# A change to a kernel

A Trainium2 kernel in raw Bass. Each change is traced through the code before it is run; then its result is given, and at the end why.

## The inputs

The reference program's inputs, by name, type and shape:

~~~text
x: float32 [16, 224, 512]
ctx_768: float32 [16, 750, 384]
L0_xattn_Wq: float32 [512, 512]
L0_xattn_bq: float32 [512]
L0_xattn_Wk: float32 [512, 384]
L0_xattn_bk: float32 [512]
L0_xattn_Wv: float32 [512, 384]
L0_xattn_bv: float32 [512]
L0_xattn_Wo: float32 [512, 512]
L0_xattn_bo: float32 [512]
L0_ffn_w1: float32 [8, 512, 256]
L0_ffn_b1: float32 [8, 256]
L0_ffn_w2: float32 [8, 256, 512]
L0_ffn_b2: float32 [8, 512]
L0_ffn_centroids: float32 [8, 512]
L0_ffn_w_route: float32 [8, 512]
~~~

## The kernel

This version passes the check below. Parts that the changes do not touch are left out, as marked.

~~~python
from contextlib import ExitStack
import concourse.bass as bass
from concourse import mybir
F32 = mybir.dt.float32
F32R = mybir.dt.float32r
ALU = mybir.AluOpType
ACT = mybir.ActivationFunctionType
AX = mybir.AxisListType
P = 128
B, NQ, D = 16, 224, 512
NKV, C = 750, 384
H, HD = 16, 32
SCALE = 1.0 / float(HD) ** 0.5
EPS = 1e-5
DC, CC = D // P, C // P
QT, QP = 2, NQ // 2
KT, KP = 6, NKV // 6
GH = 4
NG = H // GH
# ... lines 20 to 26 left out
RSQRT_STEPS = 12
SCRATCH = {}
def rsqrt(dve, done, before, src, eps, guard, v, y, tmp, first=0, last=RSQRT_STEPS):
# ... lines 30 to 47 left out
GROUPS = B * NG
SB, MB = 2, GH + 1
OS = 5
CONSTS = 5
# ... lines 52 to 55 left out
LAST = 5
LN_STEPS, Y_STEPS, LATE_STEPS = 8, 16, RSQRT_STEPS + 4
LATE = B - 1
E, DE = 8, 256
TT = B * QT
NORM_EPS2 = 1e-24
# ... lines 62 to 69 left out
DVE_LOW = W_PIECES - PE_LOW
ACT_EARLY = E + 3
XG, YO = 6, 4
CHUNK = 8
CHUNKS = TT // CHUNK
HALF_TOKENS = B * NQ // 2
WIDE = D + 4
MASKED = -1e30
# ... lines 78 to 85 stand in the diff
                      ("den", g - 1, 4), ("K1", g + 2, 0), ("V5", b, 1), ("Q", g + 3, 4), ("X2", g + 1, None),
                      ("lgs", b - 2, 1), ("mT", g + 1, 3), ("lg", b - 2, 4)]
        elif t == 1:
            order += [("X0", g + 1, None), ("K0", g + 2, 4), ("X1", g + 1, None), ("xT0", b + 1, 4),
                      ("K1", g + 2, 1), ("den", g - 1, 0), ("O0", b - 1, 4), ("X2", g + 1, None),
                      ("O1", b - 1, 4), ("xT1", b + 1, 0), ("mT", g + 1, 2), ("X0", g + 2, None)]
# ... lines 92 to 117 left out
def expert_phase(nc, x1_d, w1, b1, w2, b2, centroids, w_route, ident_d, gates_dram, out):
    x, ctxT, wqT, bq, wkT, bk, wvT, bv, woT, bo, ident, x1 = SCRATCH["attention"]
    with ExitStack() as es:
        start = -(-nc.sbuf_base // 32) * 32
        es.enter_context(nc.sbuf_tensor("arena", [P, (nc.sbuf_top - start) // 4 - 8], F32))
        def region(at):
            here = [at]
            def take(name, shape, dt=F32):
                offset, size = here[0], 2 if dt == F16 else 4
                for n in shape[1:]:
                    size *= n
                here[0] += -(-size // 32) * 32
                return nc.alloc_sbuf_tensor_at(name, shape, dt, offset=offset)
            return take, here
        def sem(name):
            return es.enter_context(nc.semaphore(name))
        rows = nc.dram_tensor("rows_d", (2 * DUMP + YO, WIDE), F32, kind="Internal").ap()
        sb, here = region(start)
        wk_h, wk_l = sb("wk_h", [P, CC, D], F32R), sb("wk_l", [P, CC, D], F32R)
        wv_h, wv_l = sb("wv_h", [P, CC, D], F32R), sb("wv_l", [P, CC, D], F32R)
        wq_h, wq_l = sb("wq_h", [P, DC, D], F32R), sb("wq_l", [P, DC, D], F32R)
        ctx_r = sb("ctx_r", [P, CC, NKV])
        ctx_h, ctx_l = sb("ctx_h", [P, CC, NKV], F32R), sb("ctx_l", [P, CC, NKV], F32R)
# ... lines 141 to 150 left out
        pr = sb("pr", [P, 2, GH, 2, NQ])
        v01 = sb("v01", [P, KT, 2 * P])
        v23 = sb("v23", [P, 2, KT, 2 * P])
        psum_p = sb("psum_p", [P, 2, GH, NQ])
        after_sums = here[0]
        mneg = sb("mneg", [GH * QT, QP], F32R)
        here[0] = after_sums + 864
# ... lines 158 to 163 stand in the diff
        x_res = sb("x_res", [P, QT, D])
        y_T = sb("y_T", [P, DC, NQ])
        o_s = sb("o_s", [P, NQ])
        rw = sb("rw", [P, DC, HD])
        here[0] = zone_end = max(here[0], zone_c + 4 * E * D + 2 * (2 * TT * P + TT * LC))
        bq_s, bk_s, bv_s = sb("bq_s", [P, NG]), sb("bk_s", [P, NG]), sb("bv_s", [P, NG])
        id_s = sb("id_s", [P, P])
        lgs = sb("lgs", [P, TT, E])
        ones, mx = sb("ones", [P, HD]), sb("mx", [P, GH * QT])
        mx_parts = sb("mx_parts", [P, GH, QT, 2])
# ... lines 174 to 177 left out
        square, length = sb("square", [P, QT]), sb("length", [P, QT])
        rw_sum, rw_sums, pull = sb("rw_sum", [2 * E, 1]), sb("rw_sums", [P, 2 * E]), sb("pull", [P, 2 * E])
# ... lines 180 to 185 stand in the diff
        b1_s, lane = in_a("b1_s", [P, 2 * E]), in_a("lane", [P, 1])
        iota, token, upper_half = in_a("iota", [P, P]), in_a("token", [P, TT]), in_a("upper_half", [P, TT])
        token16 = in_a("token16", [P, TT], F16)
        assert end_a[0] <= last_at
# ... lines 190 to 194 left out
        low, high = in_a("low", [P, 2, TT], F16), in_a("high", [P, 2, TT], F16)
# ... lines 196 to 240 left out
        in_m, end_m = region(xTs_at + 2 * CHUNKS * P * CHUNK)
        minus_one = in_m("minus_one", [P, P], F32R)
        assert end_h[0] <= zone_end
        S = es.enter_context(nc.psum_tensor("S", [P, SB, 512], F32))
        O = es.enter_context(nc.psum_tensor("O", [P, 512], F32))
        M = es.enter_context(nc.psum_tensor("M", [P, MB, 512], F32))
        w_in = [sem(f"w_in_{n}") for n in "kqvo"]
# ... lines 248 to 253 stand in the diff
        x_in, res_in, x1_out, xn_out = sem("x_in"), sem("res_in"), sem("x1_out"), sem("xn_out")
        last_in = sem("last_in")
        r_in, cent_ss, newton_c, cent_done = sem("r_in"), sem("cent_ss"), sem("newton_c"), sem("cent_done")
# ... lines 257 to 292 left out
        xnv = rows[0:2 * DUMP, 0:D].rearrange("(b t p i) d -> b i p t d", t=QT, p=QP, i=2)
        x1v = out.rearrange("(b t p) d -> b p t d", t=QT, p=QP)
        ctxv = ctxT.rearrange("b (c p) n -> b c p n", p=P)
        raw_k = pr[:].rearrange("p a b c n -> p (a b c n)")[:, 0:CC * D]
        raw_q = pr[:].rearrange("p a b c n -> p (a b c n)")[:, CC * D:CC * D + DC * D]
# ... lines 298 to 304 stand in the diff
                return v01[:, :, P * t:P * (t + 1)]
            return v23[:, par, :, P * (t - 2):P * (t - 1)]
        def bank_of(kind, n):
            return M[:, UNITS[kind, n][0], :]
        def wait_full(eng, kind, n):
            bank, count, _ = UNITS[kind, n]
            eng.wait_ge(misc_full[bank], count + 1)
        def wait_free(eng, kind, n):
            bank, count, _ = UNITS[kind, n]
# ... lines 314 to 324 stand in the diff
            return Y_STEPS * min(b, LATE) + LATE_STEPS * max(0, b - LATE)
        def shifted(b):
# ... lines 327 to 337 left out
        with nc.Block() as block:
            @block.sync
            def _(sp):
                def load_w(n, dst, src):
                    sp.dma_start(dst.rearrange("p (c n) -> p c n", n=D),
# ... lines 343 to 349 stand in the diff
                        wait_full(sp, "xT1", b - 1)
                    sp.dma_start(x_ln[0:QP, :, :], xv[b]).then_inc(x_in, 16)
                def load_res(b):
                    if b == B - 1:
                        wait_full(sp, "xT1", b)
# ... lines 355 to 360 left out
                def load_next_x(b):
                    if b < B:
                        load_x(b)
# ... lines 364 to 366 left out
                def load_next_ctx(b):
                    if b < B:
                        for c in range(CC):
                            load_ctx(b, c)
# ... lines 371 to 382 left out
                def stack_q(g):
                    if not 0 <= g < GROUPS:
                        return
                    i = g % 2
                    sp.wait_ge(qh_done, g + 1)
                    wait_free(sp, "Q", g)
                    if g >= 2:
                        sp.wait_ge(s_full, 12 * (g - 1))
                    for row, src in ((0, qh_s), (HD, qh_s), (2 * HD, ql_s)):
                        sp.dma_start(qst[row:row + HD, i, :, :].bitcast(F32),
                                     src[:, i, :].bitcast(F32)).then_inc(qst_in[i], 16)
                def stack_k_high(g):
                    if not 0 <= g < GROUPS:
                        return
                    i = g % 2
                    sp.wait_ge(kh_done, 2 * (g + 1))
                    if g >= 2:
                        sp.wait_ge(s_full, 12 * (g - 1))
                    for row in (0, 2 * HD):
                        for j in range(GH):
                            sp.dma_start(kst[row:row + HD, i, j, :].bitcast(F32),
                                         kh_s[HD * j:HD * (j + 1), i, :].bitcast(F32)).then_inc(kst_in[i], 16)
                def stack_k_low(g):
                    if not 0 <= g < GROUPS:
                        return
                    i = g % 2
                    wait_free(sp, "K0", g)
                    wait_free(sp, "K1", g)
                    if g >= 2:
                        sp.wait_ge(s_full, 12 * (g - 1))
                    for j in range(GH):
                        sp.dma_start(kst[HD:2 * HD, i, j, :].bitcast(F32),
                                     kl_s[HD * j:HD * (j + 1), i, :].bitcast(F32)).then_inc(kst_in[i], 16)
                def spread_q(g):
                    if not 0 <= g < GROUPS:
                        return
                    i = g % 2
                    sp.wait_ge(qh_done, g + 1)
                    if g >= 2:
                        sp.wait_ge(x_full, XU * (g - 1))
                    for j in range(GH):
                        sp.dma_start(q_own[HD * j:HD * (j + 1), i, :].bitcast(F32),
                                     qh_s[j:P:GH, i, :].bitcast(F32)).then_inc(own_in[i], 16)
                def put_max(g):
                    if not 0 <= g < GROUPS:
                        return
                    wait_free(sp, "mT", g)
                    sp.dma_start(qst[ONES_ROW:ONES_ROW + 1, g % 2, :, :].bitcast(F32),
                                 mneg[:, :].bitcast(F32)).then_inc(m_in, 16)
# ... lines 432 to 435 left out
                for dst, src in ((id_s[:, :], ident), (bq_s[:, :], bq), (bv_s[:, :], bv),
                                 (bo_s[:, :], bo.partition_broadcast(P))):
                    sp.dma_start(dst, src).then_inc(c_in, 16)
                for j in range(GH):
                    sp.dma_start(bk_s[HD * j:HD * (j + 1), :], bk[j:P:GH, :]).then_inc(c_in, 16)
                for dst, src in ((rc[0:E, :], centroids), (rc[E:2 * E, :], w_route)):
# ... lines 442 to 448 stand in the diff
                        src, _, lo = pieces[n]
                        sp.dma_start(lo.bitcast(F32), src).then_inc(ew_in[n], 16)
# ... lines 451 to 480 left out
                def third(g, b):
# ... lines 482 to 487 left out
                    spread_q(g + 2)
                    put_max(g + 1)
                def fourth(g, b):
                    stack_k_low(g + 1)
                    spread_q(g + 2)
                    load_next_x(b + 2)
                    stack_q(g + 1)
# ... lines 495 to 501 stand in the diff
                wait_full(sp, "O1", B - 1)
                sp.dma_start(b2_all[:, :, :], b2.rearrange("(a e) n -> a e n", a=1).broadcast_to([P, E, D])
# ... lines 504 to 517 left out
            def _(pool):
                def ctx_lo_part(b, c):
                    pool.wait_ge(ctx_hi, CC * b + c + 1)
                    if b:
                        wait_full(pool, "V5", b - 1)
                    pool.tensor_tensor(out=ctx_l[:, c, :], in0=ctx_r[:, c, :], in1=ctx_h[:, c, :],
                                       op=ALU.subtract).then_inc(ctx_lo, 1)
# ... lines 525 to 573 left out
                def y_rsqrt(b):
# ... lines 575 to 590 left out
                    pool.tensor_scalar(tmp, tmp, -0.5, 1.5, ALU.mult, ALU.add).then_inc(newton2, 1)
# ... lines 592 to 602 left out
                    pool.tensor_scalar(sq, sq, float(D), NORM_EPS2, ALU.mult, ALU.max).then_inc(newton2, 1)
# ... lines 604 to 610 left out
                    pool.tensor_scalar(tmp, tmp, -0.5, 1.5, ALU.mult, ALU.add).then_inc(newton2, 1)
                    pool.wait_ge(newton2, n + 15)
                    pool.tensor_tensor(out=ln, in0=ln, in1=tmp, op=ALU.mult).then_inc(newton2, 1)
                pool.memset(power[:, :], -0.5).then_inc(cleared, 1)
                pool.wait_ge(cleared, 1)
# ... lines 616 to 623 stand in the diff
                    wait_full(pool, "K1", GROUPS - 1)
                    pool.iota(iota[:, :], [[1, P]], base=0, channel_multiplier=0,
# ... lines 626 to 694 left out
                def add_rows(i):
# ... lines 696 to 698 left out
                    pool.indirect_dma_start(out=out[:, :],
                                            out_offset=bass.IndirectOffsetOnAxis(ap=table_t[:, i:i + 1], axis=0),
                                            in_=y_out[:, i % YO, :], in_offset=None, bounds_check=DUMP - 1,
                                            oob_is_err=False, compute_op=ALU.add).then_inc(added[i % YO], 16)
# ... lines 703 to 716 left out
                    add_rows(i)
            @block.scalar
# ... lines 719 to 725 stand in the diff
                        wait_full(act, "K1", NG * b - 1)
                        wait_full(act, "V5", b - 1)
                    act.activation(ctx_h[:, c, :], ctx_r[:, c, :], ACT.Copy).then_inc(ctx_hi, 1)
                def ctx_high(b):
                    if b < B:
                        for c in range(CC):
                            ctx_hi_part(b, c)
                def ln_apply(b):
# ... lines 734 to 736 left out
                    for qt in range(QT):
                        act.activation(x_ln[0:QP, qt, :], x_ln[0:QP, qt, :], ACT.Identity, bias=shift[0:QP, qt:qt + 1],
                                       scale=rstd[0:QP, qt:qt + 1]).then_inc(xn_done, 1)
                def xT_part(b, i):
                    if b >= B:
                        return
                    if b and i == 0:
                        wait_full(act, "Q", NG * b - 1)
                    wait_full(act, f"xT{i}", b)
                    act.activation(xT_h[:, 2 * i:2 * i + 2, :],
                                   bank_of(f"xT{i}", b)[:, 0:2 * NQ].rearrange("p (c n) -> p c n", c=2),
                                   ACT.Copy).then_inc(xT_hi, 1)
                def q_hi(g):
                    if g >= GROUPS:
                        return
                    if g >= 2:
                        act.wait_ge(own_in[g % 2], 16 * GH * (g // 2))
                        act.wait_ge(qst_in[g % 2], 48 * (g // 2))
                    wait_full(act, "Q", g)
                    act.activation(qh_s[:, g % 2, :], bank_of("Q", g)[:, 0:NQ], ACT.Identity,
                                   bias=bq_s[:, g % NG:g % NG + 1]).then_inc(qh_done, 1)
                def k_hi(g, i):
                    if g >= GROUPS:
                        return
                    off, w = KHALF[i]
                    if g >= 2 and i == 0:
                        act.wait_ge(x_full, XU * (g - 1))
                        act.wait_ge(kst_in[g % 2], 48 * GH * (g // 2))
                    wait_full(act, f"K{i}", g)
                    act.activation(kh_s[:, g % 2, off:off + w], bank_of(f"K{i}", g)[:, 0:w], ACT.Identity,
                                   bias=bk_s[:, g % NG:g % NG + 1]).then_inc(kh_done, 1)
                def v_out(b, kt):
                    if not 0 <= b < B:
                        return
# ... lines 771 to 777 stand in the diff
                    act.activation(v23[0:KP, b % 2, kt, :], bank[0:KP, 2 * P:4 * P],
                                   ACT.Copy).then_inc(freed(f"V{kt}", b), 1)
                def max_out(g):
                    if not 0 <= g < GROUPS:
                        return
                    wait_full(act, "mT", g)
                    if g:
                        act.wait_ge(m_in, 16 * g)
                    act.activation(mneg[:, :], bank_of("mT", g)[0:GH * QT, 0:QP], ACT.Copy, scale=-1.0).then_inc(freed("mT", g), 1)
# ... lines 787 to 797 left out
                def o_copy(g):
# ... lines 799 to 803 left out
                    act.activation(o_s[:, :], O[:, 0:NQ], ACT.Copy).then_inc(ocopy_done, 1)
                def o_hi(g):
                    if not 0 <= g < GROUPS:
                        return
# ... lines 808 to 813 stand in the diff
                    if not 0 <= b < B:
                        return
# ... lines 816 to 818 left out
                    act.activation(lg_parts[:, :], bank_of("lgs", b)[:, 0:NQ], ACT.Copy).then_inc(freed("lgs", b), 1)
                def y_apply(b):
# ... lines 821 to 829 left out
                    for qt in range(QT):
                        act.activation(x_res[0:QP, qt, :], residual_of(b)[0:QP, qt, :], ACT.Identity, bias=shift2[0:QP, qt:qt + 1],
                                       scale=scales[:, qt:qt + 1]).then_inc(yn_done, 1)
                def yT_part(b, i):
# ... lines 834 to 836 left out
                        wait_full(act, "lgs", b - 1)
                    wait_full(act, f"yT{i}", b)
# ... lines 839 to 861 stand in the diff
                    act.activation(pieces[DVE_LOW + k][2], (HP, Y)[k % 2], ACT.Copy).then_inc(rest_out, 1)
                def w_part(n):
                    src, hi, lo = pieces[n]
                    act.wait_ge(ew_in[n], 16)
                    act.activation(hi, lo.bitcast(F32), ACT.Copy).then_inc(ew_hi, 1)
                def after(g):
                    if g == GROUPS - 1:
                        wait_full(act, "b1", 0)
                        act.wait_ge(x_full, XU * GROUPS)
                        act.activation(b1_th[:, :], bank_of("b1", 0)[0:2 * E, 0:P], ACT.Copy).then_inc(b1_hi, 1)
                    if g == GROUPS:
                        act.wait_ge(kst_in[1], 48 * GH * (GROUPS // 2))
# ... lines 874 to 941 left out
                def fourth(g, b):
# ... lines 943 to 963 left out
                    v_out(b + 1, 2)
# ... lines 965 to 967 left out
                    exps(g, 9)
                    max_out(g + 1)
# ... lines 970 to 976 stand in the diff
                act.activation(minus_one[:, :], id_s[:, :], ACT.Copy, scale=-1.0).then_inc(masks, 1)
                for n in range(ACT_EARLY, ACT_EARLY + 2):
# ... lines 979 to 988 left out
                def x_high(i):
# ... lines 990 to 992 left out
                    act.activation(xTs[:, 0, i % 2, :, :], XT[:, i % 2, :].rearrange("p (c n) -> p c n", n=P),
                                   ACT.Copy).then_inc(xh_done, 1)
# ... lines 995 to 999 left out
                def h_high(i):
# ... lines 1001 to 1003 left out
                    act.activation(hTs[:, 0, i % 2, :, :], ht(i)[:, 0:DE].rearrange("p (c n) -> p c n", n=P),
                                   ACT.Copy).then_inc(hh_done, 1)
                def y_scale(i):
# ... lines 1007 to 1009 left out
                    act.activation(y_out[:, i % YO, :], y_raw[:, i % 2, :], ACT.Identity,
                                   scale=xg[:, i % XG, D:D + 1]).then_inc(y_done, 1)
# ... lines 1012 to 1021 left out
                        h_high(i + 1)
                    y_scale(i)
# ... lines 1024 to 1037 stand in the diff
                    dve.wait_ge(x_in, 16 * (b + 1))
                    if b:
                        dve.wait_ge(newton, LN_STEPS * b)
                    for qt in range(QT):
                        dve.bn_stats(stats[0:QP, qt, :], x_ln[0:QP, qt, :]).then_inc(ln_stat, 1)
                    dve.wait_ge(ln_stat, QT * (b + 1))
                    dve.tensor_copy(settled[:, :], ones[:, 0:1])
                    for qt in range(QT):
                        dve.bn_aggr(mv[0:QP, qt, :], stats[0:QP, qt, :]).then_inc(ln_var, 1)
                def xT_rest(b, i):
# ... lines 1048 to 1050 left out
                    dve.tensor_tensor(out=xT_l[:, 2 * i:2 * i + 2, :],
                                      in0=bank_of(f"xT{i}", b)[:, 0:2 * NQ].rearrange("p (c n) -> p c n", c=2),
                                      in1=xT_h[:, 2 * i:2 * i + 2, :], op=ALU.subtract).then_inc(freed(f"xT{i}", b), 1)
                def q_lo(g):
                    if g >= GROUPS:
                        return
                    dve.wait_ge(qh_done, g + 1)
                    dve.scalar_tensor_tensor(out=ql_s[:, g % 2, :], in0=bank_of("Q", g)[:, 0:NQ],
                                             scalar=bq_s[:, g % NG:g % NG + 1], in1=qh_s[:, g % 2, :], op0=ALU.add,
                                             op1=ALU.subtract).then_inc(freed("Q", g), 1)
                def k_lo(g, i):
                    if g >= GROUPS:
                        return
                    off, w = KHALF[i]
                    dve.wait_ge(kh_done, 2 * g + i + 1)
                    dve.scalar_tensor_tensor(out=kl_s[:, g % 2, off:off + w], in0=bank_of(f"K{i}", g)[:, 0:w],
                                             scalar=bk_s[:, g % NG:g % NG + 1], in1=kh_s[:, g % 2, off:off + w],
                                             op0=ALU.add, op1=ALU.subtract).then_inc(freed(f"K{i}", g), 1)
                def maximum(g, m):
# ... lines 1070 to 1081 left out
                def top(g):
                    if not 0 <= g < GROUPS:
                        return
                    if g:
                        wait_full(dve, "mT", g - 1)
                    dve.wait_ge(max_done, 2 * XU * (g + 1))
                    dve.tensor_reduce(mx[0:QP, :], mx_parts[0:QP].rearrange("p j q k -> p (j q) k"), AX.X,
                                      ALU.max).then_inc(top_done, 1)
# ... lines 1090 to 1151 left out
                def last_logits(qt):
# ... lines 1153 to 1155 left out
                    raw, kept = logits_of(B - 1, qt), lgs[0:QP, QT * (B - 1) + qt, :]
                    dve.scalar_tensor_tensor(out=pull[0:QP, :], in0=rw_sums[0:QP, :], scalar=mv2[0:QP, qt, 0:1], in1=raw,
                                             op0=ALU.mult, op1=ALU.subtract).then_inc(lg_copied, 1)
# ... lines 1159 to 1162 left out
                    dve.scalar_tensor_tensor(out=kept, in0=pull[0:QP, 0:E], scalar=late_y[0:QP, 1, qt:qt + 1],
                                             in1=pull[0:QP, E:2 * E], op0=ALU.mult, op1=ALU.add
                                             ).then_inc(freed("lg", B - 1) if qt else lg_copied, 1)
                    if qt == 0:
                        dve.wait_ge(lg_copied, n + 3)
                def keep_logits(b, qt):
# ... lines 1169 to 1179 left out
                    dve.scalar_tensor_tensor(out=kept, in0=both[:, 0:E], scalar=length[0:QP, qt:qt + 1], in1=kept,
                                             op0=ALU.mult, op1=ALU.add).then_inc(freed("lg", b) if qt else lg_copied, 1)
                dve.memset(ones[:, :], 1.0).then_inc(consts, 1)
# ... lines 1183 to 1203 stand in the diff
                    dve.tensor_tensor(out=lo, in0=lo.bitcast(F32), in1=hi, op=ALU.subtract).then_inc(ew_lo, 1)
                def after(g):
                    if g == GROUPS - 1:
                        dve.wait_ge(b1_hi, 1)
                        dve.tensor_tensor(out=b1_tl[:, :], in0=bank_of("b1", 0)[0:2 * E, 0:P], in1=b1_th[:, :],
                                          op=ALU.subtract).then_inc(freed("b1", 0), 1)
# ... lines 1210 to 1268 left out
                def fourth(g, b):
# ... lines 1270 to 1273 left out
                    maximum(g + 1, 2)
                    maximum(g + 1, 3)
                    k_lo(g + 2, 1)
                    invert(g - 1)
                    normalise(g - 1)
                    ln_stats(b + 2)
                    maximum(g + 1, 4)
# ... lines 1281 to 1287 stand in the diff
                    return ap.unsqueeze(2).broadcast_to([QP, TT, E])
                lg, cd, ranks = lgs[0:QP, :, :], cand[0:QP, :, :], first_of[0:QP, :, :]
# ... lines 1290 to 1294 left out
                dve.tensor_reduce(m1, lg, AX.X, ALU.max).then_inc(route, 1)
# ... lines 1296 to 1300 left out
                dve.tensor_reduce(bs, cd, AX.X, ALU.max).then_inc(route, 1)
# ... lines 1302 to 1304 left out
                dve.scalar_tensor_tensor(out=lg, in0=p1.bitcast(F32), scalar=MASKED, in1=lg, op0=ALU.mult,
                                         op1=ALU.add).then_inc(route, 1)
                dve.wait_ge(route, 6)
                dve.tensor_reduce(m2, lg, AX.X, ALU.max).then_inc(route, 1)
                dve.wait_ge(route, 7)
                dve.tensor_tensor(out=gp, in0=m2, in1=m1, op=ALU.subtract).then_inc(route, 1)
# ... lines 1311 to 1314 left out
                dve.tensor_reduce(bs, cd, AX.X, ALU.max).then_inc(route, 1)
# ... lines 1316 to 1461 left out
            def _(pe):
                def claim(kind, n):
                    bank, count, reduced = UNITS[kind, n]
                    if count:
                        pe.wait_ge(misc_free[bank], count)
                    if reduced:
                        pe.wait_ge(max_done, reduced)
                    return M[:, bank, :], misc_full[bank]
                def transpose_x(b, i):
                    if b >= B:
                        return
                    out, full = claim(f"xT{i}", b)
                    pe.wait_ge(xn_done, QT * (b + 1))
                    for c in range(2):
                        for qt in range(QT):
                            o = c * NQ + qt * QP
                            last = pe.transpose(out[:, o:o + QP], x_ln[0:QP, qt, P * (2 * i + c):P * (2 * i + c + 1)],
                                                id_s[0:QP, 0:QP])
                    last.then_inc(full, 1)
                def transpose_y(b, i):
                    if not 0 <= b < B:
                        return
                    out, full = claim(f"yT{i}", b)
                    source = x_res
                    if b == B - 1:
                        source = residual_of(b)
# ... lines 1488 to 1498 left out
                def logits(b):
                    if not 0 <= b < B:
                        return
                    out, full = claim("lgs", b)
                    wait_free(pe, "yT0", b)
                    wait_free(pe, "yT1", b)
                    if b == 0:
                        wait_free(pe, "rw", 0)
                    for c in range(DC):
                        last = pe.matmul(out[HD * c:HD * (c + 1), 0:NQ], rw[:, c, :], y_T[:, c, :], start=True, stop=True)
                    last.then_inc(full, 1)
                def turn_logits(b):
                    if not 0 <= b < B:
                        return
                    out, full = claim("lg", b)
# ... lines 1514 to 1517 left out
                    last.then_inc(full, 1)
                def project_k(g, i):
                    if g >= GROUPS:
                        return
                    off, w = KHALF[i]
                    out, full = claim(f"K{i}", g)
                    if i == 0:
                        pe.wait_ge(ctx_lo, CC * (g // NG + 1))
                    cols = slice(P * (g % NG), P * (g % NG + 1))
                    for c in range(CC):
                        last = split3(pe, out[:, 0:w], (wk_h[:, c, cols], wk_l[:, c, cols]),
                                      (ctx_h[:, c, off:off + w], ctx_l[:, c, off:off + w]), c == 0, c == CC - 1)
                    last.then_inc(full, 1)
                def project_q(g):
                    if g >= GROUPS:
                        return
                    out, full = claim("Q", g)
                    if g % NG == 0:
# ... lines 1536 to 1542 stand in the diff
                                      (xT_h[:, c, :], xT_l[:, c, :]), c == 0, c == DC - 1)
                    last.then_inc(full, 1)
                def project_v(b, kt, part):
                    if not 0 <= b < B:
                        return
                    if part == 0:
                        claim(f"V{kt}", b)
# ... lines 1550 to 1556 stand in the diff
                        last = split3(pe, out[0:KP, :], (ctx_h[:, c, keys], ctx_l[:, c, keys]),
                                      (wv_h[:, c, :], wv_l[:, c, :]), c == 0, c == CC - 1)
                    if part:
                        last.then_inc(full, 1)
                def score_for_max(g, u):
                    if not 0 <= g < GROUPS:
                        return
                    if u == 0:
                        pe.wait_ge(kh_done, 2 * (g + 1))
                        pe.wait_ge(own_in[g % 2], 16 * GH * (g // 2 + 1))
# ... lines 1567 to 1580 left out
                def transpose_max(g):
                    if not 0 <= g < GROUPS:
                        return
                    out, full = claim("mT", g)
                    pe.wait_ge(top_done, g + 1)
                    pe.transpose(out[0:GH * QT, 0:QP], mx[0:QP, :], id_s[0:QP, 0:QP]).then_inc(full, 1)
# ... lines 1587 to 1617 left out
                def denominators(g):
                    if not 0 <= g < GROUPS:
                        return
                    out, full = claim("den", g)
# ... lines 1622 to 1632 left out
                    last.then_inc(full, 1)
                def project_o(b, qt, part):
                    if not 0 <= b < B:
                        return
                    if part == 0:
# ... lines 1638 to 1644 stand in the diff
                        n = (NG * b + c) % OS
                        last = split3(pe, out[0:QP, :], (oT_h[:, n, rows], oT_l[:, n, rows]),
# ... lines 1647 to 1666 stand in the diff
                        out, full = claim("b1", 0)
                        pe.transpose(out[0:2 * E, 0:P], b1_s[:, :], id_s[:, :]).then_inc(full, 1)
                def first(g, b):
                    score_for_max(g + 1, 0)
                    project_k(g + 2, 0)
# ... lines 1672 to 1747 left out
                def fourth(g, b):
# ... lines 1749 to 1777 left out
                    score_for_max(g + 1, 2)
                    score(g, 8)
                    project_v(b + 1, 3, 0)
                    score(g, 9)
                    score(g, 10)
                    project_v(b + 1, 3, 1)
# ... lines 1784 to 1790 stand in the diff
                    _, hi, lo = pieces[DVE_LOW + k]
                    banks, out = ((GH - 1, GH), HP) if k % 2 == 0 else ((0, 1), Y)
# ... lines 1793 to 1878 left out
def kernel(**inputs):
# ... lines 1880 to 1883 left out
    order = np.arange(D).reshape(NG, GH, HD).transpose(0, 2, 1).reshape(-1)
# ... lines 1885 to 1908 left out
    x1 = nc.dram_tensor("x1", (B * NQ, D), F32, kind="Internal").ap()
# ... lines 1910 to 1914 left out
~~~

## The check

Each version is built for the chip and then run in the instruction-level simulator with its race detector on. The run must end, and the outputs must be finite and agree with the reference within bounds. A version can fail by a data race, a semaphore race, a deadlock, NaN or inf, wrong values, a read of memory that it has not written, or a refusal by the build. The simulator fills memory that was never written with NaN and refuses most reads of bytes that still belong to an earlier tile.

## Change 1, to the kernel above

~~~diff
--- before.py
+++ after.py
@@ -78,8 +78,10 @@
 GAP_STEP = 8
 C_LOADS = 4 + GH
 def bank_plan():
-    order = [("xT0", 0, 0), ("xT1", 0, 1), ("rw", 0, 2)]
-    for g in range(-2, GROUPS + LAST):
+    order = [("xT0", 0, 0), ("xT1", 0, 1), ("K0", 0, 2), ("K1", 0, 3), ("Q", 0, 4), ("V0", 0, 0), ("V1", 0, 1),
+             ("X0", 0, None), ("K0", 1, 4), ("X1", 0, None), ("Q", 1, 4), ("X2", 0, None), ("K1", 1, 4),
+             ("V2", 0, 0), ("mT", 0, 1), ("V3", 0, 2), ("rw", 0, 3)]
+    for g in range(GROUPS + LAST):
         t, b = g % NG, g // NG
         if t == 0:
             order += [("X0", g + 1, None), ("K0", g + 2, 4), ("V4", b, 0), ("Q", g + 2, 4), ("X1", g + 1, None),
@@ -158,6 +160,7 @@
         lg_parts, pick = sb("lg_parts", [P, NQ]), sb("pick", [P, 2 * E])
         zone_c = here[0] = after_sums + 2 * (GH - 1) * NQ * 4
         wo_h, wo_l = sb("wo_h", [P, DC, D], F32R), sb("wo_l", [P, DC, D], F32R)
+        turned_at = here[0]
         oT_h, oT_l = sb("oT_h", [P, OS, NQ], F32R), sb("oT_l", [P, OS, NQ], F32R)
         zone_y = here[0]
         bo_s = sb("bo_s", [P, D])
@@ -180,6 +183,9 @@
         css, cve, cinv, ctmp = sb("css", [E, 1]), sb("cve", [E, 1]), sb("cinv", [E, 1]), sb("ctmp", [E, 1])
         shift, power, settled = sb("shift", [P, QT]), sb("power", [P, QT]), sb("settled", [P, 1])
         assert here[0] <= nc.sbuf_top
+        in_r, end_r = region(turned_at)
+        raw_o = in_r("raw_o", [P, DC * D])
+        assert end_r[0] <= zone_y
         in_a, end_a = region(start)
         w1_h, w1_l = in_a("w1_h", [P, E, DC, DE], F32R), in_a("w1_l", [P, E, DC, DE], F32R)
         b1_hl, ones_r = in_a("b1_hl", [P, E, DE], F32R), in_a("ones_r", [P, P], F32R)
@@ -248,6 +254,7 @@
         c_in = sem("c_in")
         cleared = sem("cleared")
         w_hi, w_lo = sem("w_hi"), sem("w_lo")
+        wk_hi, wk_lo = sem("wk_hi"), sem("wk_lo")
         consts = sem("consts")
         ctx_in = [sem(f"ctx_in{c}") for c in range(CC)]
         ctx_hi, ctx_lo = sem("ctx_hi"), sem("ctx_lo")
@@ -298,7 +305,6 @@
         raw_v = v01[:].rearrange("p a n -> p (a n)")
         rc = y_T[:].rearrange("p c n -> p (c n)")[0:2 * E, 0:D]
         squares = psum_p[:].rearrange("p a c n -> p (a c n)")[0:E, 0:D]
-        raw_o = v23[:].rearrange("p a b n -> p (a b n)")[:, 0:DC * D]
         def v_of(g):
             t, par = g % NG, g // NG % 2
             if t < 2:
@@ -314,11 +320,9 @@
             eng.wait_ge(misc_free[bank], count + 1)
         def freed(kind, n):
             return misc_free[UNITS[kind, n][0]]
-        def heads_apart(dst, raw, n):
-            if n:
-                return dst[:, :, :], raw.rearrange("p (c n) -> p c n", n=D)
-            return (dst[:, :, :].rearrange("p c (g j d) -> p (c g) j d", j=GH, d=HD),
-                    raw.rearrange("p (a d j) -> p a j d", d=HD, j=GH))
+        def key_heads(dst, c):
+            return (dst[:, c, :].rearrange("p (g j d) -> p g j d", j=GH, d=HD),
+                    raw_k[:, D * c:D * (c + 1)].rearrange("p (g d j) -> p g j d", d=HD, j=GH))
         def residual_of(b):
             return x_ln if b == B - 1 else x_res
         def roots(b):
@@ -343,7 +347,7 @@
                                  src.rearrange("(c p) n -> p c n", p=P)).then_inc(w_in[n], 16)
                 def load_ctx(b, c):
                     if b:
-                        sp.wait_ge(ctx_lo, CC * (b - 1) + c + 1)
+                        sp.wait_ge(ctx_lo, CC * (b - 1) + c + 1 if b > 1 else CC)
                     sp.dma_start(ctx_r[:, c, :], ctxv[b, c]).then_inc(ctx_in[c], 16)
                 def load_x(b):
                     if b:
@@ -442,7 +446,7 @@
                     sp.dma_start(dst, src).then_inc(r_in, 16)
                 load_w(1, raw_q, wqT)
                 load_w(2, raw_v, wvT)
-                load_w(3, raw_o, woT)
+                load_w(3, raw_o[:, :], woT)
                 load_res(0)
                 def load_pieces(first, last):
                     for n in range(first, last):
@@ -495,7 +499,15 @@
                     store_xn(b - 1)
                     stack_k_high(g + 1)
                     put_max(g + 1)
-                for g in range(-2, GROUPS + LAST):
+                spread_q(0)
+                stack_k_high(0)
+                stack_q(0)
+                stack_k_low(0)
+                spread_q(1)
+                load_next_x(1)
+                load_next_ctx(1)
+                put_max(0)
+                for g in range(GROUPS + LAST):
                     before(g)
                     (first, second, third, fourth)[g % NG](g, g // NG)
                     after(g)
@@ -616,8 +628,7 @@
                 pool.memset(kst[ONES_ROW:P, :, :, :].bitcast(F32), 1.0).then_inc(cleared, 1)
                 pool.wait_ge(cleared, 2)
                 ln_rsqrt(0)
-                for c in range(CC):
-                    ctx_lo_part(0, c)
+                ctx_lo_part(0, 0)
                 pool.wait_ge(newton, LN_STEPS)
                 pool.wait_ge(ctx_lo, CC)
                 def constants():
@@ -719,7 +730,7 @@
             def _(act):
                 def w_split(dst, raw, scale, n):
                     act.wait_ge(w_in[n], 16)
-                    act.activation(*heads_apart(dst, raw, n), ACT.Copy, scale=scale).then_inc(w_hi, 1)
+                    act.activation(dst[:, :, :], raw.rearrange("p (c n) -> p c n", n=D), ACT.Copy, scale=scale).then_inc(w_hi, 1)
                 def ctx_hi_part(b, c):
                     act.wait_ge(ctx_in[c], 16 * (b + 1))
                     if b and c == 0:
@@ -771,7 +782,7 @@
                     if kt == 0 and b:
                         act.wait_ge(pv_done, 3 * (NG * (b - 1) + 2))
                     if kt == 0 and b == 0:
-                        act.wait_ge(w_lo, 4)
+                        act.wait_ge(w_lo, 2)
                     wait_full(act, f"V{kt}", b)
                     bank = bank_of(f"V{kt}", b)
                     act.activation(v01[0:KP, kt, :], bank[0:KP, 0:2 * P], ACT.Copy)
@@ -808,6 +819,8 @@
                     wait_free(act, "den", g)
                     if g >= OS:
                         wait_full(act, "O1", (g - OS) // NG)
+                    if g == 0:
+                        act.wait_ge(w_lo, 3)
                     act.activation(oT_h[:, g % OS, :], o_s[:, :], ACT.Identity,
                                    bias=bv_s[:, g % NG:g % NG + 1]).then_inc(oh_done, 1)
                 def keep_parts(b):
@@ -839,23 +852,29 @@
                     act.activation(y_T[:, 2 * i:2 * i + 2, :],
                                    bank_of(f"yT{i}", b)[:, 0:2 * NQ].rearrange("p (c n) -> p c n", c=2),
                                    ACT.Copy).then_inc(freed(f"yT{i}", b), 1)
+                def wk_split(c):
+                    hi, raw = key_heads(wk_h, c)
+                    act.activation(hi, raw, ACT.Copy).then_inc(wk_hi, 1)
+                def centre_squares():
+                    act.wait_ge(r_in, 32)
+                    act.activation(squares, rc[0:E, :], ACT.Square, accum_out=css[:, :]).then_inc(cent_ss, 1)
+                def router_weights():
+                    wait_full(act, "rw", 0)
+                    act.activation(rw_sums[0:QP, :], bank_of("rw", 0)[0:QP, 2 * E * DC:2 * E * (DC + 1)], ACT.Copy)
+                    act.activation(rw[:, :, 0:2 * E], bank_of("rw", 0)[:, 0:2 * E * DC].rearrange("p (c e) -> p c e", e=2 * E),
+                                   ACT.Copy).then_inc(freed("rw", 0), 1)
                 ctx_hi_part(0, 0)
-                w_split(wk_h, raw_k, 1.0, 0)
+                act.wait_ge(w_in[0], 16)
+                for c in range(CC):
+                    wk_split(c)
                 ctx_hi_part(0, 1)
                 ctx_hi_part(0, 2)
-                act.wait_ge(c_in, 16 * C_LOADS)
-                act.wait_ge(r_in, 32)
-                act.activation(squares, rc[0:E, :], ACT.Square, accum_out=css[:, :]).then_inc(cent_ss, 1)
                 ln_apply(0)
                 w_split(wq_h, raw_q, SCALE, 1)
+                act.wait_ge(c_in, 16 * C_LOADS)
                 xT_part(0, 0)
                 xT_part(0, 1)
                 w_split(wv_h, raw_v, 1.0, 2)
-                wait_full(act, "rw", 0)
-                act.activation(rw_sums[0:QP, :], bank_of("rw", 0)[0:QP, 2 * E * DC:2 * E * (DC + 1)], ACT.Copy)
-                act.activation(rw[:, :, 0:2 * E], bank_of("rw", 0)[:, 0:2 * E * DC].rearrange("p (c e) -> p c e", e=2 * E),
-                               ACT.Copy).then_inc(freed("rw", 0), 1)
-                w_split(wo_h, raw_o, 1.0, 3)
                 act.wait_ge(consts, CONSTS)
                 def rest_part(k):
                     act.wait_ge(rest_full, k + 1)
@@ -970,7 +989,21 @@
                     v_out(b + 1, 3)
                     exps(g, 10)
                     exps(g, 11)
-                for g in range(-2, GROUPS + LAST):
+                k_hi(0, 0)
+                centre_squares()
+                k_hi(0, 1)
+                w_split(wo_h, raw_o[:, :], 1.0, 3)
+                q_hi(0)
+                v_out(0, 0)
+                v_out(0, 1)
+                k_hi(1, 0)
+                q_hi(1)
+                k_hi(1, 1)
+                v_out(0, 2)
+                max_out(0)
+                v_out(0, 3)
+                router_weights()
+                for g in range(GROUPS + LAST):
                     (first, second, third, fourth)[g % NG](g, g // NG)
                     after(g)
                 wait_full(act, "O1", B - 1)
@@ -1024,14 +1057,17 @@
             @block.vector
             def _(dve):
                 def w_rest(dst, hi, raw, scale, n):
-                    dve.wait_ge(w_hi, n + 1)
-                    low, source = heads_apart(dst, raw, n)
-                    if n == 0:
-                        dve.tensor_tensor(out=low, in0=source, in1=heads_apart(hi, raw, n)[0],
-                                          op=ALU.subtract).then_inc(w_lo, 1)
-                        return
-                    dve.scalar_tensor_tensor(out=low, in0=source, scalar=scale, in1=hi[:, :, :],
-                                             op0=ALU.mult, op1=ALU.subtract).then_inc(w_lo, 1)
+                    dve.wait_ge(w_hi, n)
+                    dve.scalar_tensor_tensor(out=dst[:, :, :], in0=raw.rearrange("p (c n) -> p c n", n=D), scalar=scale,
+                                             in1=hi[:, :, :], op0=ALU.mult, op1=ALU.subtract).then_inc(w_lo, 1)
+                def wk_rest(c):
+                    dve.wait_ge(wk_hi, c + 1)
+                    low, raw = key_heads(wk_l, c)
+                    dve.tensor_tensor(out=low, in0=raw, in1=key_heads(wk_h, c)[0], op=ALU.subtract).then_inc(wk_lo, 1)
+                def ctx_rest(c):
+                    dve.wait_ge(ctx_hi, c + 1)
+                    dve.tensor_tensor(out=ctx_l[:, c, :], in0=ctx_r[:, c, :], in1=ctx_h[:, c, :],
+                                      op=ALU.subtract).then_inc(ctx_lo, 1)
                 def ln_stats(b):
                     if b >= B:
                         return
@@ -1183,21 +1219,23 @@
                 dve.memset(qst[ONES_ROW:P, :, :, :].bitcast(F32), 0.0).then_inc(consts, 1)
                 dve.memset(rw[:, :, 2 * E:HD], 0.0).then_inc(consts, 1)
                 ln_stats(0)
-                w_rest(wk_l, wk_h, raw_k, 1.0, 0)
+                for c in range(CC):
+                    wk_rest(c)
+                ctx_rest(1)
+                ctx_rest(2)
                 dve.wait_ge(c_in, 16 * C_LOADS)
                 dve.tensor_scalar(bq_s[:, :], bq_s[:, :], SCALE, None, ALU.mult).then_inc(consts, 1)
                 dve.tensor_reduce(pick[:, :], id_s[:, :].rearrange("p (c n) -> p n c", n=HD)[:, 0:2 * E, :], AX.X,
                                   ALU.add).then_inc(consts, 1)
-                dve.wait_ge(cent_ss, 1)
-                rsqrt(dve, newton_c, 0, css[:, :], NORM_EPS2, ALU.max, cve[:, :], cinv[:, :], ctmp[:, :])
-                dve.tensor_scalar(rc[0:E, :], rc[0:E, :], cinv[:, 0:1], None, ALU.mult).then_inc(cent_done, 1)
-                dve.wait_ge(cent_done, 1)
-                dve.tensor_reduce(rw_sum[:, :], rc[:, :], AX.X, ALU.add).then_inc(cent_done, 1)
                 w_rest(wq_l, wq_h, raw_q, SCALE, 1)
                 xT_rest(0, 0)
                 xT_rest(0, 1)
-                w_rest(wv_l, wv_h, raw_v, 1.0, 2)
-                w_rest(wo_l, wo_h, raw_o, 1.0, 3)
+                def router_norms():
+                    dve.wait_ge(cent_ss, 1)
+                    rsqrt(dve, newton_c, 0, css[:, :], NORM_EPS2, ALU.max, cve[:, :], cinv[:, :], ctmp[:, :])
+                    dve.tensor_scalar(rc[0:E, :], rc[0:E, :], cinv[:, 0:1], None, ALU.mult).then_inc(cent_done, 1)
+                    dve.wait_ge(cent_done, 1)
+                    dve.tensor_reduce(rw_sum[:, :], rc[:, :], AX.X, ALU.add).then_inc(cent_done, 1)
                 def w_part(n):
                     src, hi, lo = pieces[n]
                     dve.wait_ge(ew_hi, n + 1)
@@ -1281,7 +1319,24 @@
                     maximum(g + 1, 5)
                     o_lo(g - 1)
                     top(g + 1)
-                for g in range(-2, GROUPS + LAST):
+                k_lo(0, 0)
+                w_rest(wv_l, wv_h, raw_v, 1.0, 2)
+                k_lo(0, 1)
+                q_lo(0)
+                w_rest(wo_l, wo_h, raw_o[:, :], 1.0, 3)
+                maximum(0, 0)
+                maximum(0, 1)
+                k_lo(1, 0)
+                maximum(0, 2)
+                maximum(0, 3)
+                q_lo(1)
+                maximum(0, 4)
+                maximum(0, 5)
+                top(0)
+                k_lo(1, 1)
+                router_norms()
+                ln_stats(1)
+                for g in range(GROUPS + LAST):
                     (first, second, third, fourth)[g % NG](g, g // NG)
                     after(g)
                 def over_e(ap):
@@ -1536,7 +1591,7 @@
                         wait_free(pe, "xT0", g // NG)
                         wait_free(pe, "xT1", g // NG)
                     if g == 0:
-                        pe.wait_ge(w_lo, 2)
+                        pe.wait_ge(w_lo, 1)
                     cols = slice(P * (g % NG), P * (g % NG + 1))
                     for c in range(DC):
                         last = split3(pe, out[:, 0:NQ], (wq_h[:, c, cols], wq_l[:, c, cols]),
@@ -1550,7 +1605,7 @@
                     if kt == 0 and part == 0:
                         pe.wait_ge(ctx_lo, CC * (b + 1))
                     if b == 0 and kt == 0 and part == 0:
-                        pe.wait_ge(w_lo, 3)
+                        pe.wait_ge(w_lo, 2)
                     out, full = M[:, UNITS[f"V{kt}", b][0], :], misc_full[UNITS[f"V{kt}", b][0]]
                     keys = slice(KP * kt, KP * (kt + 1))
                     for c in ((0,), (1, 2))[part]:
@@ -1638,7 +1693,7 @@
                         claim(f"O{qt}", b)
                         pe.wait_ge(ol_done, NG * (b + 1))
                     if b == 0 and qt == 0 and part == 0:
-                        pe.wait_ge(w_lo, 4)
+                        pe.wait_ge(w_lo, 3)
                     out, full = M[:, UNITS[f"O{qt}", b][0], :], misc_full[UNITS[f"O{qt}", b][0]]
                     rows = slice(QP * qt, QP * (qt + 1))
                     for c in ((0, 1), (2, 3))[part]:
@@ -1647,20 +1702,15 @@
                                       (wo_h[:, c, :], wo_l[:, c, :]), c == 0, c == NG - 1)
                     if part:
                         last.then_inc(full, 1)
-                pe.wait_ge(c_in, 16 * C_LOADS)
-                transpose_x(0, 0)
-                transpose_x(0, 1)
-                out, full = claim("rw", 0)
-                pe.wait_ge(cent_done, 2)
-                pe.matmul(out[0:QP, 2 * E * DC:2 * E * (DC + 1)], rw_sum[:, :].broadcast_to([2 * E, QP]), id_s[0:2 * E, 0:2 * E],
-                          start=True, stop=True)
-                for c in range(DC):
-                    last = pe.transpose(out[:, 2 * E * c:2 * E * (c + 1)], rc[:, P * c:P * (c + 1)],
-                                        id_s[0:2 * E, 0:2 * E])
-                last.then_inc(full, 1)
-                pe.wait_ge(w_lo, 1)
-                pe.wait_ge(consts, CONSTS)
-                pe.wait_ge(cleared, 2)
+                def turn_router():
+                    out, full = claim("rw", 0)
+                    pe.wait_ge(cent_done, 2)
+                    pe.matmul(out[0:QP, 2 * E * DC:2 * E * (DC + 1)], rw_sum[:, :].broadcast_to([2 * E, QP]),
+                              id_s[0:2 * E, 0:2 * E], start=True, stop=True)
+                    for c in range(DC):
+                        last = pe.transpose(out[:, 2 * E * c:2 * E * (c + 1)], rc[:, P * c:P * (c + 1)],
+                                            id_s[0:2 * E, 0:2 * E])
+                    last.then_inc(full, 1)
                 def after(g):
                     if g == GROUPS - 1:
                         pe.wait_ge(eb_in, 16)
@@ -1784,7 +1834,32 @@
                     score(g, 11)
                     transpose_max(g + 1)
                     values(g, 1)
-                for g in range(-2, GROUPS + LAST):
+                pe.wait_ge(c_in, 16 * C_LOADS)
+                transpose_x(0, 0)
+                transpose_x(0, 1)
+                pe.wait_ge(wk_lo, CC)
+                project_k(0, 0)
+                project_k(0, 1)
+                pe.wait_ge(consts, CONSTS)
+                pe.wait_ge(cleared, 2)
+                project_q(0)
+                project_v(0, 0, 0)
+                project_v(0, 0, 1)
+                project_v(0, 1, 0)
+                project_v(0, 1, 1)
+                score_for_max(0, 0)
+                project_k(1, 0)
+                score_for_max(0, 1)
+                project_q(1)
+                score_for_max(0, 2)
+                project_k(1, 1)
+                project_v(0, 2, 0)
+                project_v(0, 2, 1)
+                transpose_max(0)
+                project_v(0, 3, 0)
+                project_v(0, 3, 1)
+                turn_router()
+                for g in range(GROUPS + LAST):
                     (first, second, third, fourth)[g % NG](g, g // NG)
                     after(g)
                 def rest_part(k):
~~~

### Trace

1. Hunks in order.
- `bank_plan`: hand-written start-up order; loop from g = 0.
- `turned_at`, `raw_o` [P, 2048] placed over `oT_h`/`oT_l`; the `v23` view is removed.
- New semaphores `wk_hi`, `wk_lo`; `key_heads` replaces `heads_apart`.
- `load_ctx`: wait value for b = 1; `load_w(3, raw_o[:, :], …)`.
- SP start-up calls.
- Pool: only `ctx_lo_part(0, 0)`.
- ACT: `w_split` serves n = 1..3; `v_out` waits `w_lo` 2; `o_hi(0)` waits `w_lo` 3; `wk_split`, `centre_squares`, `router_weights`; start-up list.
- DVE: `w_rest` waits `w_hi >= n`; `wk_rest`, `ctx_rest`, `router_norms`; start-up list.
- PE: `w_lo` waits lowered by one; `turn_router`; start-up list.

2. Space. `raw_o` is 2048 × 4 = 8192 bytes. `oT_h` and `oT_l` are 5 × 224 × 4 = 4480 each, 8960 together, so `assert end_r[0] <= zone_y` holds. Nothing grows.

3. Weight counts. `w_hi` rises on ACT only: wq gives 1, wv 2, wo 3, matching `dve.wait_ge(w_hi, n)`. `w_lo` rises on DVE only, in the order wq, wv, wo. So `project_q` (1), `project_v` (2), `v_out` (2, before `v01` overwrites `raw_v`) and `project_o` (3) each name the right write. `wk_hi` and `wk_lo` have one producer each, and `pe.wait_ge(wk_lo, CC)` takes the full 3. `key_heads` views are [p, 4, 4, 32] on both sides.

4. `ctx_lo`: who increments it for batch 0? Pool's `ctx_lo_part(0, 0)` adds 1 after `ctx_hi >= 1`. DVE's `ctx_rest(1)` and `ctx_rest(2)` add 1 each after `ctx_hi >= 2` and `>= 3`. Nothing orders Pool against DVE, so values 1 and 2 are ambiguous. Does any line wait on them?
- `load_ctx`: the expression parses as `(CC*(b-1)+c+1) if b > 1 else CC`. b = 1 waits 3 for every c; b = 2 waits 4, 5, 6; b = 15 waits 43, 44, 45.
- `project_k` waits `CC * (g // NG + 1)`, `project_v` waits `CC * (b + 1)`, Pool waits `CC`: 3 at the lowest.
Can increment 4 arrive before the first three? Pool's `pool.wait_ge(ctx_lo, CC)` stands before its batch-1 work, and the batch-1 loads also wait for 3. Value 3 therefore means exactly those three writes, and values from 4 come from Pool alone. The printed waits are unambiguous.

5. Does `raw_o` collide with `oT_h`/`oT_l`? The DMA writes it and raises `w_in[3]`; ACT reads after that wait; DVE reads after `w_hi >= 3`. The first `oT_h` write is `o_hi(0)`, behind `act.wait_ge(w_lo, 3)`, which follows both reads. `raw_o` also covers the first 8192 − 4480 = 3712 bytes of `oT_l`. `o_lo` is left out; it runs on DVE later than `w_rest(wo…)`, and its own waits cannot be read here. The printed read of `oT_h` under that name is in `project_o`, behind `ol_done`.

6. Bank order against PE order. PE claims xT0, xT1, K0·0, K1·0, Q·0, V0, V1, X0, K0·1, X1, Q·1, X2, K1·1, V2, mT·0, V3, rw: the same sequence as `order`. Per bank:
- bank 0: xT0, V0, V2; bank 1: xT1, V1, mT; bank 2: K0·0, V3; bank 3: K1·0, rw; bank 4: Q·0, K0·1, Q·1, K1·1.
The frees are `xT_rest`, `k_lo`, `q_lo`, `v_out`, `max_out`, `router_weights`, each present once in the lists. How the X units (bank `None`) set `reduced` is left out.

7. Deadlock walk. PE's `project_k(0,0)` needs `wk_lo` 3 and `ctx_lo` 3, both issued on DVE before `w_rest(wq)`. `project_q(0)` needs `xT_rest(0,0/1)` and `consts` 5, issued earlier still. V0 needs `w_lo` 2: DVE gives it after `k_lo(0,0)`, which needs `k_hi(0,0)`, which needs K0·0 only. DVE's `w_rest(wo)` needs `w_hi` 3, issued on ACT after `k_hi(0,1)`; `centre_squares` between them needs only `r_in`, whose loads SP issues before its start-up list. K0·1 needs `q_lo(0)`; Q·1 needs `k_lo(1,0)`, behind `maximum(0,1)` on X0; K1·1 needs `q_lo(1)`, behind `maximum(0,3)` on X1. `transpose_max(0)` needs `top(0)` and `v_out(0,1)`. `turn_router` needs `router_norms`, behind `k_lo(1,1)`, whose `k_hi(1,1)` precedes `router_weights` on ACT. Each dependency points backwards in PE order.

8. SP list. `spread_q(0)` waits `qh_done` 1; `stack_k_low(0)` waits `k_lo(0,1)`; `spread_q(1)` waits `q_hi(1)`; `load_next_x(1)` waits xT1·0 full; `put_max(0)` waits `max_out(0)`. DVE's `ln_stats(1)` waits `x_in >= 32`, and `load_next_x(1)` depends on nothing after that point. `kst_in[0]` collects 8 + 4 DMAs = 192 = `48 * GH`. The old `third`/`fourth` at g = −2, −1 issued stack 0 and spreads 0 and 1, and the new list has these. `before` and the rest of `third` are left out.

9. Removed waits. ACT's `c_in` wait moves later but stays before `k_hi`/`q_hi`, the readers of `bk_s`, `bq_s`. `ln_apply(0)` reads `shift` and `rstd`, not those loads. `act.wait_ge(consts, CONSTS)` precedes `q_hi(0)`, covering the scaled `bq_s`. PE's `consts` and `cleared` waits now follow `project_k(0,·)`, which reads only `wk_*` and `ctx_*`.

10. Later router work: do its aliases get overwritten early? `rc` lies in `y_T`, first written by `yT_part` on ACT, after `router_weights` has waited for rw full, so the PE reads of `rc` are complete. `squares` lies in `psum_p`, written by ACT; the later writers of `psum_p` are left out, and DVE's main loop follows its `cent_ss` wait. `raw_k` and `raw_q` lie in `pr`; ACT's `exps` come after `k_hi(0,0)` (K0·0 full implies `wk_lo` 3) and `v_out(0,0)` (`w_lo` 2). `logits(0)` keeps `wait_free(pe, "rw", 0)`.

11. Context reload. `load_next_ctx(1)` overwrites `ctx_r` after `ctx_lo` 3, when every read by ACT, Pool and DVE has completed, because each low part waited on its `ctx_hi`. `ctx_hi_part(1, 0)` waits K1·3 and V5·0 full. `ctx_rest` has the operand dtypes of the Pool form, all in SBUF from partition 0, legal on DVE; it writes `ctx_l[:, 1]` and `[:, 2]`, disjoint from Pool's `[:, 0]`.

12. Weighing. No printed line gives a certain fault. The riskiest new item is the two-engine `ctx_lo`, closed by the `else CC` branch in `load_ctx` and by `pool.wait_ge(ctx_lo, CC)`. Next is `raw_o` over `oT_h`, closed by `act.wait_ge(w_lo, 3)` in `o_hi`. Remaining risk sits in left-out code: `o_lo` against the `raw_o` read, and any call of the old g = −2, −1 trips missing from the new lists. The forecast is a pass.

Verdict before the run: it passes the check (chance of passing: 66 in 100).

### Result

The version passed the check.

## Why change 1 passed

A near version deadlocked:

~~~text
DeadlockException: Deadlock detected!
simulate(): machine quiescent with 32 timeline(s) still parked — deadlock:
  core 0 I-12570: parked on SemWait { wait: SyncWait { sync_type: semaphore, id: 139, ant_name: Some("misc_full4"), wait_mode: sem_ge_imm, wait_value: Some(24), wait_reg: None }, receive_overhead_ns: 11 }
  core 0 I-17494: parked on SemWait { wait: SyncWait { sync_type: semaphore, id: 107, ant_name: Some("w_lo"), wait_mode: sem_ge_imm, wait_value: Some(4), wait_reg: None }, receive_overhead_ns: 29 }
[cut]
~~~

From that version to this one:

~~~diff
--- before.py
+++ after.py
@@ -1694,5 +1694,5 @@
                         pe.wait_ge(ol_done, NG * (b + 1))
                     if b == 0 and qt == 0 and part == 0:
-                        pe.wait_ge(w_lo, 4)
+                        pe.wait_ge(w_lo, 3)
                     out, full = M[:, UNITS[f"O{qt}", b][0], :], misc_full[UNITS[f"O{qt}", b][0]]
                     rows = slice(QP * qt, QP * (qt + 1))
~~~

The change moves the key weights onto `wk_hi`/`wk_lo`, so in the printed code `w_lo` is raised only by DVE's `w_rest`, called three times: wq, wv, wo. It ends at 3, one lower than before, so a wait for the same write drops by one and no wait may stay at 4; the wait in `v_out` drops from 4 to 2, since `raw_o` no longer lies in `v23`. The rule comes from the code: a wait above the total of a semaphore's increments is never met.

The one hunk of the diff from the near version shows the place that could break. The near version kept `pe.wait_ge(w_lo, 4)` in `project_o`, a line that was right in the earlier kernel, where `w_rest(wk_l, wk_h, raw_k, 1.0, 0)` gave a fourth increment. The message matches it: I-17494 is parked on `w_lo` with wait value 4. The engine is not named, but this wait, which PE reaches at `project_o(0, 0, 0)`, is the only line that differs from the passing version. I-12570, parked on `misc_full4` at 24, is likely a consumer of bank 4 that starves because PE raises `misc_full` and has stopped.

With `pe.wait_ge(w_lo, 3)` the wait is met by `w_rest(wo_l, wo_h, raw_o[:, :], 1.0, 3)`, the write of `wo_l` that `project_o` reads; that call waits `w_hi` 3, so `wo_h` is complete too. The two-engine `ctx_lo` holds because no printed wait asks for 1 or 2. A run on the chip: not run.

The trace in hindsight. Step 3 decided it: three `w_lo` increments in the order wq, wv, wo, and `project_o` waiting for 3. Step 9 is true but incomplete in "`ln_apply(0)` reads `shift` and `rstd`, not those loads": it also reads and rewrites `x_ln`; none of the printed `c_in` loads fills `x_ln`, so the conclusion stands. Step 7 is false in three places: `ctx_lo` 3 is not issued on DVE alone, since one increment is Pool's `ctx_lo_part(0, 0)`; `xT_rest(0, 0)` and `xT_rest(0, 1)` follow `w_rest(wq…)` and the last two `consts` increments follow `ctx_rest(2)`, so they are not "earlier still"; and `centre_squares` stands before `k_hi(0, 1)`, not between it and the wo split. None of these closes a cycle. Steps 5, 6, 8, 9 and 10 rested on left-out lines: `o_lo`, `reduced` for the X units, `before`, the waits in `ln_apply`, the writers of `psum_p`; step 7 assumed the waits of `maximum`. The pass settles, in the simulator, the doubts of step 12: `o_lo` against `raw_o`, and calls missing from the start-up lists.

To carry over. When a change moves one producer off a counting semaphore onto a new one, recount the remaining increments in order and check every wait on the old semaphore against the new total, including waits far from the edit such as the one in `project_o`.
